# A change to a kernel

A Trainium2 kernel in raw Bass for eight cores. Each change is traced through the code before it is run; then its result is given, and at the end why.

## The inputs

From the reference program:

~~~python
kernel_name = 'mk_recurrent_d1_jaxref_1024_0486b5'
def setup_inputs(seed: int = 0):
    np.random.seed(seed)
    _w = jnp.asarray
    def _L0_attn_setup():
        import jax, jax.numpy as jnp
        import numpy as np
        NUM_HEADS = 16
        USE_MASKING = True
        NEG_INF = -1000000000.0
        key = jax.random.key(seed)
        k1, k2 = jax.random.split(key)
        B, S, D = (2, 2048, 1024)
        x = jax.random.normal(k1, (B, S, D), dtype=jnp.float32)
        qkv_weights = jax.random.normal(k2, (D, 3 * D), dtype=jnp.float32) * (1.0 / np.sqrt(D))
        return {'x': x, 'qkv_weights': qkv_weights}
    _L0_attn_in = _L0_attn_setup()
    def _L0_ffn_setup():
        import jax, jax.numpy as jnp
        import numpy as np
        B, S, IN, OUT = (4, 8192, 1024, 1024)
        EPS = 1e-06
        def _xla_quantized_matmul(x2d, weight_q, weight_scale):
            amax = jnp.max(jnp.abs(x2d), axis=-1, keepdims=True)
            x_scale = jnp.maximum(amax, EPS) / 127.0
            x_q = jnp.clip(jnp.round(x2d / x_scale), -128, 127).astype(jnp.int8)
            acc = jax.lax.dot_general(x_q, weight_q, (((1,), (1,)), ((), ())), preferred_element_type=jnp.int32)
            return acc.astype(jnp.float32) * x_scale * weight_scale[None, :]
        key = jax.random.key(seed)
        k1, k2, k3, k4 = jax.random.split(key, 4)
        x = jax.random.normal(k1, (B, S, IN), dtype=jnp.float32)
        weight_q = jax.random.randint(k2, (OUT, IN), -128, 128, dtype=jnp.int32).astype(jnp.int8)
        weight_scale = jax.random.uniform(k3, (OUT,), dtype=jnp.float32, minval=0.001, maxval=0.01)
        bias = jax.random.normal(k4, (OUT,), dtype=jnp.float32) * 0.01
        return {'x': x, 'weight_q': weight_q, 'weight_scale': weight_scale, 'bias': bias}
    _L0_ffn_in = _L0_ffn_setup()
    _d = {
        "L0_attn_x": _L0_attn_in["x"],
        "L0_attn_qkv_weights": _L0_attn_in["qkv_weights"],
        "L0_ffn_weight_q": _L0_ffn_in["weight_q"],
        "L0_ffn_weight_scale": _L0_ffn_in["weight_scale"],
        "L0_ffn_bias": _L0_ffn_in["bias"],
    }
    _x0 = _d["L0_attn_x"]
    _d["L0_attn_x"] = jax.random.normal(jax.random.fold_in(jax.random.key(seed), 1), (4, 4096, 1024), dtype=_x0.dtype)
    del _x0
    return _d
~~~

## The kernel

This version passes the check below. Parts that the changes do not touch are left out, as marked.

~~~python
import numpy as np
import ml_dtypes
import concourse.bass as bass
import concourse.mybir as mybir
from contextlib import ExitStack
from concourse.bass_utils import run_bass_kernel_spmd
F32 = mybir.dt.float32
BF16 = mybir.dt.bfloat16
I8 = mybir.dt.int8
AF = mybir.ActivationFunctionType
ALU = mybir.AluOpType
AX = mybir.AxisListType
D = 1024
DL = 512
NPAIR = 4
NH = 8
TC = 512
EPS_LN = 1e-5
EPS_Q = 1e-6
INV127 = 1.0 / 127.0
MAGIC = 12582912.0
NE = 6
NQ = 5
NX = 6
ORDER = (3, 0, 4, 1, 5, 2, 6, 7)
FFN = (0, 0, 4, 2, 5, 4, 7, 10)
LAG, HOLD = 3, 1
class Plan:
    def __init__(self, NT, NC):
        self.NT, self.NC = NT, NC
        self.seq = []
        self.units = [(c, h, w) for c in ORDER for h in range(NH) for w in range(2 * c + 2)]
        self.group = {(c, h): n for n, (c, h) in enumerate((c, h) for c in ORDER for h in range(NH))}
        self.ends = {}
        for u, (c, h, w) in enumerate(self.units):
            self.ends[c, h] = u
        self.first_part()
        self.second_part()
        self.residuals()
        self.place = {}
        count = {}
        for e in self.seq:
            key = self.ended(e) if e[0] in ("v", "q", "f") else e
            if key is None:
                continue
            for name in (e[0],) + (("gate",) if e[0] in ("gt", "gm", "out") else ()):
                self.place[name, key] = count.get(name, 0)
                count[name] = count.get(name, 0) + 1
        self.banks()
    @staticmethod
    def split(e):
        n = 3 if e[0] == "q" else 2
        return e[:n], e[n:] or None
    def ended(self, e):
        key, part = self.split(e)
        return key if part in (None, (1, 7)) else None
    def banks(self):
        self.bank, self.before = {}, {}
        last, turn = [None] * 4, 0
        for e in self.seq:
            if e[0] not in ("tr", "v", "q", "xt", "f"):
                continue
            key, part = self.split(e)
            if e[0] == "tr":
                at = (e[1] % 2,)
            elif e[0] in ("v", "q") and part is None:
                turn = 1 - turn
                at = (turn + 2 if key in self.soon else turn,)
            elif part in (None, (0, 0)):
                at = (0, 1)
            else:
                continue
            self.bank[key] = at[0]
            self.before[key] = sorted({last[b] for b in at if last[b]}, key=str)
            for b in at:
                last[b] = key
    def at(self, *key):
        return self.place[key[0], key]
    def pieces(self, u):
        c, h, w = self.units[u]
        if w < 2 * c:
            return ((2 * w, 0, 0), (2 * w + 1, 0, 512))
        if w == 2 * c:
            return ((4 * c, 0, 0), (4 * c + 3, 384, 128))
        return ((4 * c + 1, 128, 0), (4 * c + 2, 256, 256))
    def gate(self, *key):
        return self.place["gate", key]
    def token(self, n):
        return 4 * ORDER[n // 4 - 1] + n % 4
    def residuals(self):
        seq, self.added = [], []
        for e in self.seq:
            seq.append(e)
            if e == self.begun:
                seq.extend((("res", 0), ("res", 1)))
            if e[0] in ("gt", "out"):
                self.added.append(e)
                seq.append(("res", len(self.added) + 1))
        self.seq = [e for e in seq if e[0] != "res" or e[1] < len(self.added)]
    def first_part(self):
# ... lines 101 to 105 left out
        NV = 4 * ORDER[0] + 4
        over = min(NV, 20)
        soon = [(NT - over + over * j // NV, ("v", j)) for j in range(NV)]
        soon += [(max(NT - NPAIR + f, NV - 1), ("q", ORDER[0], f)) for f in range(NPAIR)]
        self.soon = {e for i, e in soon}
# ... lines 111 to 129 left out
    def fillers(self):
        NT, NC, NU = self.NT, self.NC, len(self.units)
        at = {x: n for n, x in enumerate(self.units)}
        groups = []
        def add(e, by, after=-1):
            if e not in self.soon:
                groups.append({"e": e, "w": 0.45 if e[0] == "xt" else 2.0, "by": by, "after": after})
        for m, c in enumerate(ORDER):
            for f in range(NPAIR):
                before = NPAIR * m + f - NQ
                after = self.ends[ORDER[before // NPAIR], 2 * (before % NPAIR) + 1] if before >= 0 else -1
                add(("q", c, f), min(at[c, 2 * f, 0] - 5, at[c, 0, 2 * c + 1] if f else NU), after)
            if c > max(ORDER[:m], default=-1):
                for j in range(4 * max(ORDER[:m], default=-1) + 4, 4 * c + 4):
                    add(("v", j), at[c, 0, j // 2 if j < 4 * c else 2 * c + (j % 4 in (1, 2))] - 12)
        dues = []
        for c, many in zip(ORDER, FFN):
            length = NH * (2 * c + 2) - (16 if c == ORDER[-1] else 0)
            dues += [at[c, 0, 0] + length * (j + 1) // many - 4 for j in range(many)]
        for n, by in enumerate(dues):
            add(("xt", n), by - 6)
            add(("f", n), by, self.ends[self.token(n) // 4, NH - 1] + LAG if n >= 4 else -1)
        groups.sort(key=lambda g: g["by"])
        return groups
    def second_part(self):
        NT, NC, units, seq = self.NT, self.NC, self.units, self.seq
        NU = len(units)
        room = [1.0 if w < 2 * c else 0.2 for c, h, w in units]
        groups = self.fillers()
        have = set(self.soon)
        open_group = []
        later = []
        gated = set()
        outs = []
        now = {"u": -1, "end": -9, "steps": 0}
        def fire(item):
# ... lines 166 to 176 left out
            if kind == "pq":
                after(99, 2, "xtq", n)
        def after(steps, upto, kind, n):
            later.append((now["steps"] + steps, now["u"] + upto, (kind, n)))
        def later_due():
            for item in list(later):
                if item in later and (item[0] <= now["steps"] or item[1] <= now["u"]):
                    fire(item)
        def all_later(kinds):
            while any(it[2][0] in kinds for it in later):
                fire(next(it for it in later if it[2][0] in kinds))
        def flush():
            while outs and len(gated) == 4:
                seq.append(("out", outs.pop(0)))
        def prepare(n):
            if n + 1 < NT:
                after(0, 1, "pl", n + 1)
            if n < NT:
                after(0, 1, "pn", n)
                after(3, 4, "pm", n)
                after(10, 7, "pq", n)
        def begin(g):
            groups.remove(g)
            e = g["e"]
            if e[0] != "xt":
                open_group.extend(e + (half, k) for half in (0, 1) for k in range(8))
            else:
                all_later(("pl", "pn", "pm", "pq"))
                seq.append(e)
                now["end"] = now["u"]
                prepare(e[1] + 1)
        def step():
            e = open_group.pop(0)
            key, part = self.split(e)
            if e[0] == "f" and part == (0, 7):
                all_later(("th", "gate"))
            seq.append(e)
            now["steps"] += 1
            if part == (1, 7):
                have.add(key)
                now["end"] = now["u"]
                if e[0] == "f":
                    after(2, 4, "th", e[1])
                    after(6, 7, "gate", e[1])
        def pace(u):
            most = 0.0
            w = 0.125 * len(open_group)
            r, v = 0.0, u
            for g in groups:
                while v < g["by"] and v < NU:
                    r += room[v]
                    v += 1
                w += g["w"]
                most = max(most, w / max(r, 0.5))
            return most
        def may(g, u):
            if g["e"][0] in ("xt", "f"):
                first = next(h for h in groups if h["e"][0] in ("xt", "f"))
                if first is not g or g["e"][0] == "xt" and any(
                        it[2][0] in ("pq", "xtq") for it in later):
                    return False
            if now["end"] > u - 2:
                return False
            return g["after"] < u
        def demand(e):
            while e not in have:
                if open_group:
                    step()
                else:
                    begin(next(g for g in groups if g["e"] == e))
        def av(u):
            c, h, w = units[u]
            if h == 0:
                for jb, o, base in self.pieces(u):
                    demand(("v", jb))
            seq.append(("av", u))
            if w == 2 * c + 1:
                for f in range(NPAIR):
                    demand(("q", c, f))
                seq.append(("no", self.group[c, h]))
                if c == ORDER[-1] and h % 2:
                    outs.append(h // 2)
                    flush()
# ... lines 260 to 262 left out
        pend = []
        credit = 0.0
        for u, (c, h, w) in enumerate(units):
            now["u"] = u
            demand(("q", c, h // 2))
            seq.append(("sc", u))
            pend.append(u)
            while len(pend) > LAG and not (units[pend[0]][2] == 0 and len(pend) <= LAG + HOLD):
                av(pend.pop(0))
            credit += room[u] * pace(u)
            held = any(units[v][2] == 2 * units[v][0] + 1 for v in pend[:1])
            if not held:
                later_due()
            while credit > 0.0:
                if open_group:
                    credit -= 0.125
                    step()
                    if not held:
                        later_due()
                    continue
# ... lines 283 to 299 left out
def build_program(S=4096):
    NT = S // 128
    NC = S // TC
    G = S // 64
    plan = Plan(NT, NC)
    units = plan.units
    chunk_head = {n: ch for ch, n in plan.group.items()}
    nc = bass.Bass("TRN2", target_bir_lowering=False)
    x_h = nc.dram_tensor("x", [S, D], F32, kind="ExternalInput").ap()
    xr_h = nc.dram_tensor("xr", [S, DL], F32, kind="ExternalInput").ap()
    wq_h = nc.dram_tensor("wq", [D, DL], F32, kind="ExternalInput").ap()
    wk_h = nc.dram_tensor("wk", [D, DL], F32, kind="ExternalInput").ap()
    wv_h = nc.dram_tensor("wv", [D, DL], F32, kind="ExternalInput").ap()
    w8_h = nc.dram_tensor("w8", [D, DL], I8, kind="ExternalInput").ap()
    wsc_h = nc.dram_tensor("wsc", [DL], F32, kind="ExternalInput").ap()
    bia_h = nc.dram_tensor("bia", [DL], F32, kind="ExternalInput").ap()
    idb_h = nc.dram_tensor("idb", [128, 128], BF16, kind="ExternalInput").ap()
    out_h = nc.dram_tensor("out", [S, DL], F32, kind="ExternalOutput").ap()
    stack = ExitStack()
    def sb(name, shape, dt, st=stack):
        return st.enter_context(nc.sbuf_tensor(name, shape, dt))
    def ps(name, shape, dt):
        return stack.enter_context(nc.psum_tensor(name, shape, dt))
    def sem(name):
        return stack.enter_context(nc.semaphore(name))
    kT = sb("kT", [128, 4 * G, 64], BF16)
    v_aug = sb("v_aug", [128, NT, 8, 65], BF16)
# ... lines 327 to 330 left out
    idb = sb("idb_s", [128, 128], BF16)
# ... lines 332 to 339 left out
    xsc = sb("xsc", [128, NT], F32)
    linv = [sb(f"linv{i}", [128, 4], F32) for i in range(2)]
    wscB = sb("wscB", [128, DL], F32)
# ... lines 343 to 351 left out
    eT = [sb(f"eT{i}", [128, 1024], BF16) for i in range(NE)]
    x2 = [sb(f"x2_{i}", [128, D], F32) for i in range(2)]
    xqb = sb("xqb", [128, D], BF16)
    xqT = [sb(f"xqT{i}", [128, 8, 128], BF16) for i in range(2)]
    gB = sb("gB", [128, 4, DL], BF16)
    oS = [sb(f"oS{i}", [128, 4, 65], F32) for i in range(2)]
    z1 = sb("z1", [128, DL], F32)
    th = sb("th", [128, DL], F32)
    xres = [sb(f"xres{i}", [128, 512], F32) for i in range(2)]
    att = [xnT[:, c, :, :].rearrange("p k n -> p (k n)").bitcast(F32).rearrange(
        "p (t n) -> p t n", t=4) for c in range(NC)]
    sT = [ps(f"sT{i}", [128, 1024], F32) for i in range(2)]
    O = ps("O", [128, 2, 512], F32)
    pm = ps("pm", [128, 2, 512], F32)
    pmb = pm[:].bitcast(BF16)
    s_wk = [sem(f"wk_in{j}") for j in range(4)]
    s_wv, s_wq, s_w8 = (sem(n) for n in ("wv_in", "wq_in", "w8_in"))
    s_wkc = [sem("act_wk"), sem("pool_wk")]
    s_cst, s_id, s_st = sem("const_in"), sem("ident_in"), sem("out_at")
    s_x = [sem(f"x_in{i}") for i in range(NX)]
# ... lines 372 to 378 left out
    s_tr, s_xT, s_k, s_sca = sem("pe_tr"), sem("act_xnT"), sem("pe_k"), sem("dve_scatter")
    s_v, s_q, s_xt, s_f = (sem("pe_" + n) for n in ("v", "q", "xt", "ffn"))
    s_vev, s_qev, s_xqT, s_fev = (sem("dve_" + n) for n in ("v", "q", "xqT", "z"))
    s_pn, s_pmx, s_pq1, s_pq = sem("pool_xn"), sem("dve_max"), sem("dve_quant1"), sem("dve_quant")
    s_z, s_th, s_gt1, s_gate = sem("pool_z"), sem("act_tanh"), sem("dve_gate1"), sem("dve_gate")
    s_sc, s_exp, s_msk, s_av = sem("pe_scores"), sem("act_exp"), sem("pool_mask"), sem("pe_av")
    s_O, s_li, s_att, s_res = sem("dve_O"), sem("dve_linv"), sem("dve_att"), sem("pool_out")
    s_half1 = sem("pe_half")
    def weights(dst, src):
        return dict(out=dst[:], in_=src.rearrange("(kk p) f -> p kk f", p=128))
    def rows(h, c, P):
        return h[TC * c:TC * c + TC, 128 * P:128 * P + 128].rearrange("(t p) d -> p t d", p=128)
    def qplace(c, f):
        n = NPAIR * ORDER.index(c) + f
        return n % NQ, n // NQ
    def out_of_bank(key):
        return {"tr": s_xT, "v": s_vev, "q": s_qev, "xt": s_xqT, "f": s_fev}[key[0]], plan.at(*key) + 1
# ... lines 396 to 399 left out
    def staged(j):
        return wkst[j // 2][:, 2 * (j % 2):2 * (j % 2) + 2, :]
    def psum(key):
        b = plan.bank[key]
        return O[:, b - 2, :] if b >= 2 else pm[:, b, :]
    def sync_program(s):
        for e in plan.seq:
            if e[0] == "wk":
                for j in range(4):
                    s.dma_start(out=staged(j), in_=wk_h[256 * j:256 * j + 256, :].rearrange(
                        "(kk p) f -> p kk f", p=128)).then_inc(s_wk[j], 16)
            elif e[0] == "load":
                i = e[1]
                if i >= NX:
                    s.wait_ge(s_xn[i % 2], (i - NX) // 2 + 1)
                s.dma_start(out=xst[i % NX][:], in_=x_h[128 * i:128 * i + 128, :]).then_inc(s_x[i % NX], 16)
            elif e[0] == "pl":
                n, i = e[1], plan.token(e[1])
                if n < 2:
                    s.wait_ge(s_k, NT)
                else:
                    s.wait_ge(s_pq, n - 1)
                s.dma_start(out=x2[n % 2][:], in_=x_h[128 * i:128 * i + 128, :]).then_inc(s_x2[n % 2], 16)
            elif e[0] == "res":
                m = e[1]
                src, n = plan.added[m]
                if m >= 2:
                    s.wait_ge(s_res, m - 1)
                if src == "gt":
                    i = plan.token(n)
                    s.dma_start(out=xres[m % 2][:], in_=xr_h[128 * i:128 * i + 128, :]).then_inc(s_xr[m % 2], 16)
                else:
                    s.dma_start(out=xres[m % 2][:].rearrange("p (t d) -> p t d", t=4),
                                in_=rows(xr_h, ORDER[-1], n)).then_inc(s_xr[m % 2], 16)
            elif e[0] == "q" and plan.ended(e):
                c, f = e[1:3]
                p, n = qplace(c, f)
                s.wait_ge(s_qev, plan.at("q", c, f) + 1)
                for r in (0, 64):
                    s.dma_start(out=qT[64 - r:128 - r, 1, p, :], in_=qT[r:r + 64, 0, p, :]).then_inc(s_qsw[p], 16)
            elif e[0] == "gt":
                i = plan.token(e[1])
                s.wait_ge(s_res, plan.added.index(e) + 1)
                s.dma_start(out=out_h[128 * i:128 * i + 128, :], in_=att[i // 4][:, i % 4, :]).then_inc(s_st, 16)
            elif e[0] == "out":
                c, P = ORDER[-1], e[1]
                s.wait_ge(s_res, plan.added.index(e) + 1)
                s.dma_start(out=rows(out_h, c, P), in_=att[c][:, :, 128 * P:128 * P + 128]).then_inc(s_st, 16)
        s.wait_ge(s_st, 16 * NT)
    def pool_program(g):
        g.memset(nhalf[:], -0.5).then_inc(s_half, 1)
        for e in plan.seq:
# ... lines 452 to 484 left out
                g.wait_ge(s_x2[n % 2], 16 * (n // 2 + 1))
                g.tensor_scalar(x2[n % 2][:], x2[n % 2][:], rstd[:, i:i + 1], nmr[:, i:i + 1],
                                ALU.mult, ALU.add).then_inc(s_pn, 1)
            elif e[0] == "f" and e[2:] == (1, 7):
                g.wait_ge(s_fev, e[1] + 1)
                g.tensor_tensor(z1[:], z1[:], biaB[:], ALU.add).then_inc(s_z, 1)
            elif e[0] == "sc" and e[1] in masked:
                u = e[1]
                (jb, o, base), (jb2, o2, base2) = plan.pieces(u)
                apart = base2 + o2 - base - o
                dg = eT[u % NE][:, base + o:base + o + 2 * apart].rearrange(
                    "p (b n) -> p b n", b=2)[:, :, 0:128]
                g.wait_ge(s_exp, u + 1)
                g.affine_select(dg, dg, [[0, 2], [1, 128]], ALU.is_ge, 0.0, base=0,
                                channel_multiplier=-1).then_inc(s_msk, 1)
            elif e[0] in ("gt", "out"):
# ... lines 501 to 507 left out
                g.wait_ge(s_xr[m % 2], 16 * (m // 2 + 1))
                g.wait_ge(s_gate, plan.gate(*e) + 1)
                g.tensor_tensor(a, a, r, ALU.add).then_inc(s_res, 1)
    def vector_program(v):
        v.memset(v_aug[:, :, :, 64:65], 2.0).then_inc(s_ones, 1)
        for e in plan.seq:
            if e[0] == "stats":
# ... lines 515 to 527 left out
            elif e[0] == "pm":
                n = e[1]
                col = slice(n, n + 1)
                v.wait_ge(s_pn, n + 1)
                v.reduce_max(amx[:, col], x2[n % 2][:], AX.X, apply_absolute_value=True).then_inc(s_pmx, 1)
                v.wait_ge(s_pmx, 4 * n + 1)
                v.tensor_scalar_max(amx[:, col], amx[:, col], EPS_Q).then_inc(s_pmx, 1)
                v.wait_ge(s_pmx, 4 * n + 2)
                v.tensor_scalar_mul(xsc[:, col], amx[:, col], INV127)
                v.reciprocal(qinv[:, col], amx[:, col]).then_inc(s_pmx, 1)
                v.wait_ge(s_pmx, 4 * n + 3)
                v.tensor_scalar_mul(qinv[:, col], qinv[:, col], 127.0).then_inc(s_pmx, 1)
            elif e[0] == "pq":
# ... lines 541 to 545 left out
                if n >= 1:
                    v.wait_ge(s_xt, n)
                v.tensor_scalar_sub(xqb[:], x2[n % 2][:], MAGIC).then_inc(s_pq, 1)
            elif e[0] == "xt":
                n = e[1]
                v.wait_ge(s_xt, n + 1)
                v.tensor_copy(xqT[n % 2][:].rearrange("p k (r t) -> p r k t", r=2),
                              pmb[:, :, 0:512].rearrange("p r (k t) -> p r k t", k=8)).then_inc(s_xqT, 1)
            elif e[0] == "v" and plan.ended(e):
                key, part = plan.split(e)
                i = e[1]
                v.wait_ge(s_v, plan.at(*key) + 1)
                if part is None:
                    v.tensor_copy(v_aug[:, i, :, 0:64], psum(key).rearrange(
                        "p (h e) -> p h e", h=8)).then_inc(s_vev, 1)
                else:
                    v.tensor_copy(v_aug[:, i, :, 0:64].rearrange("p (g h) e -> p g h e", g=2),
                                  pm[:, :, 0:256].rearrange("p g (h e) -> p g h e", h=4)).then_inc(s_vev, 1)
            elif e[0] == "q" and plan.ended(e):
                key, part = plan.split(e)
                to = qT[:, 0, qplace(*key[1:])[0], :]
                v.wait_ge(s_q, plan.at(*key) + 1)
                if part is None:
                    v.tensor_copy(to, psum(key)).then_inc(s_qev, 1)
                else:
                    v.tensor_copy(to.rearrange("p (g n) -> p g n", g=2), pm[:, :, 0:256]).then_inc(s_qev, 1)
            elif e[0] == "f" and plan.ended(e):
                n = e[1]
                v.wait_ge(s_f, n + 1)
                if n == 0:
                    v.wait_ge(s_cst, 32)
                else:
                    v.wait_ge(s_gate, plan.gate("gt" if n > 4 else "gm", n - 1) + 1)
                v.scalar_tensor_tensor(z1[:].rearrange("p (g n) -> p g n", g=2), pm[:, :, 0:256],
                                       xsc[:, n:n + 1], wscB[:].rearrange("p (g n) -> p g n", g=2),
                                       ALU.mult, ALU.mult).then_inc(s_fev, 1)
            elif e[0] == "gt":
                n, i = e[1], plan.token(e[1])
                c, j = i // 4, i % 4
                v.wait_ge(s_th, n + 1)
                v.scalar_tensor_tensor(th[:], th[:], 1.0, z1[:], ALU.add, ALU.mult).then_inc(s_gt1, 1)
                v.wait_ge(s_gt1, plan.at(*e) + 1)
                v.wait_ge(s_att, plan.group[c, NH - 1] + 1)
                v.tensor_tensor(att[c][:, j, :], att[c][:, j, :], th[:], ALU.mult).then_inc(s_gate, 1)
            elif e[0] == "gm":
                n = e[1]
# ... lines 592 to 594 left out
            elif e[0] == "no":
                n = e[1]
                c, h = chunk_head[n]
                v.wait_ge(s_av, plan.ends[c, h] + 1)
                v.reduce_sum(oS[n % 2][:].rearrange("p t e -> p (t e)"),
                             O[:, :, 0:260].rearrange("p r n -> p n r"), AX.X).then_inc(s_O, 1)
                v.wait_ge(s_O, n + 1)
                v.reciprocal(linv[n % 2][:], oS[n % 2][:, :, 64]).then_inc(s_li, 1)
                v.wait_ge(s_li, n + 1)
                if h == 0:
                    v.wait_ge(s_q, 1 + max(plan.at("q", c, f) for f in range(NPAIR)))
                    v.wait_ge(s_v, 1 + max(plan.at("v", 4 * c + j) for j in range(4)))
                v.tensor_tensor(att[c][:, :, 64 * h:64 * h + 64], oS[n % 2][:, :, 0:64],
                                linv[n % 2][:].unsqueeze(2).to_broadcast([128, 4, 64]),
                                ALU.mult).then_inc(s_att, 1)
            elif e[0] == "out":
                P = e[1]
                a = att[ORDER[-1]][:, :, 128 * P:128 * P + 128]
                v.wait_ge(s_att, plan.group[ORDER[-1], 2 * P + 1] + 1)
                v.wait_ge(s_gate, plan.gate("gm", 3) + 1)
                v.tensor_tensor(a, a, gB[:, :, 128 * P:128 * P + 128], ALU.mult).then_inc(s_gate, 1)
    def scalar_program(a):
        a.dma_start(out=idb[:], in_=idb_h).then_inc(s_id, 16)
        a.wait_ge(s_half, 1)
        a.activation(warm[:], nhalf[:], AF.Identity)
        for e in plan.seq:
            if e[0] == "cast" and e[1] % 2 == 0:
                j = e[1]
                a.wait_ge(s_wk[j], 16)
                a.activation(Wk[:, 2 * j:2 * j + 2, :], staged(j), AF.Copy).then_inc(s_wkc[0], 1)
            elif e[0] == "cst":
                a.dma_start(out=wscB[:], in_=wsc_h.partition_broadcast(128)).then_inc(s_cst, 16)
                a.dma_start(out=biaB[:], in_=bia_h.partition_broadcast(128)).then_inc(s_cst, 16)
            elif e[0] == "norm" and e[1] % 2 == 0:
# ... lines 629 to 632 left out
                a.activation(xnb[i % 3][:], xst[i % NX][:], AF.Identity, bias=nmr[:, i:i + 1],
                             scale=rstd[:, i:i + 1]).then_inc(s_xn[0], 1)
            elif e[0] == "tr":
                i = e[1]
                c, j = i // 4, i % 4
                a.wait_ge(s_tr, i + 1)
                a.activation(xnT[:, c, :, 128 * j:128 * j + 128],
                             pmb[:, i % 2, :].rearrange("p (k f) -> p k f", k=8),
                             AF.Copy).then_inc(s_xT, 1)
            elif e[0] == "th":
                i = e[1]
                a.wait_ge(s_z, i + 1)
                a.activation(th[:], z1[:], AF.Tanh, scale=0.5).then_inc(s_th, 1)
            elif e[0] == "sc":
                u = e[1]
                (jb, o, base), (jb2, o2, base2) = plan.pieces(u)
                used = slice(base + o, base2 + 512)
                a.wait_ge(s_sc, u + 1)
                a.activation(eT[u % NE][:, used], sT[u % 2][:, used], AF.Exp, scale=0.125).then_inc(s_exp, 1)
    def tensor_program(t):
        def wait_out(key):
            sem_out, count = out_of_bank(key)
            t.wait_ge(sem_out, count)
        def bank_free(key):
            for x in plan.before[key]:
                wait_out(x)
        def half_rows(part, group, left, right, done):
            half, k = part
            if half == 1 and k == 0:
                t.wait_ge(s_half1, 2 * group + 2)
            for r in (0, 1):
                g = r ^ half
                ins = t.matmul(pm[:, g, 0:256], left[64 * r:64 * r + 64],
                               right[64 * r:64 * r + 64, 256 * g:256 * g + 256],
                               start=(half == 0 and k == 0), stop=(half == 1 and k == 7),
                               skip_group_check=True)
                if half == 0 and k == 7:
                    ins.then_inc(s_half1, 1)
            if half == 1 and k == 7:
                ins.then_inc(done, 1)
        halves = 0
        exps = 0
        for e in plan.seq:
            if e[0] == "tr":
                i = e[1]
                pv = pmb[:, i % 2, :]
                if i == 0:
                    t.wait_ge(s_id, 16)
                bank_free(e)
                t.wait_ge(s_xn[i % 2], i // 2 + 1)
                for k in range(8):
                    ins = t.transpose(pv[:, 128 * k:128 * k + 128],
                                      xnb[i % 3][:, 128 * k:128 * k + 128], idb[:])
                ins.then_inc(s_tr, 1)
            elif e[0] == "kk":
                i = e[1]
                c, j = i // 4, i % 4
                if i >= 4:
                    t.wait_ge(s_sca, i - 3)
                t.wait_ge(s_xT, i + 1)
                for m in (0, 1):
                    for k in range(8):
                        if i == 0 and m == 0 and k % 2 == 0:
                            t.wait_ge(s_wkc[k // 2 % 2], k // 4 + 1)
                        for h in (0, 1):
                            ins = t.matmul(
                                kbank(i)[64 * h:64 * h + 64, 256 * m:256 * m + 256],
                                xnT[:, c, k, 128 * j + 64 * m:128 * j + 64 * m + 64],
                                Wk[:, k, 256 * h:256 * h + 256], start=(k == 0), stop=(k == 7))
                ins.then_inc(s_k, 1)
            elif e[0] == "xt":
                n = e[1]
                bank_free(e)
                t.wait_ge(s_pq, n + 1)
                for k in range(8):
                    for r in (0, 1):
                        ins = t.transpose(pmb[:, r, 64 * k:64 * k + 64],
                                          xqb[64 * r:64 * r + 64, 128 * k:128 * k + 128],
                                          idb[64 * r:64 * r + 64, 64 * r:64 * r + 64])
                ins.then_inc(s_xt, 1)
            elif e[0] in ("v", "q", "f"):
                key, part = plan.split(e)
                if part in (None, (0, 0)):
                    bank_free(key)
                    if key == ("v", 0):
                        t.wait_ge(s_wv, 16)
                    elif key == ("q", ORDER[0], 0):
                        t.wait_ge(s_wq, 16)
                    elif e[0] == "f":
                        if e[1] == 0:
                            t.wait_ge(s_w8, 16)
                        wait_out(("xt", e[1]))
                    halves += part is not None
                if e[0] == "v":
                    i = e[1]
                    operands = [(xnT[:, i // 4, k, 128 * (i % 4):128 * (i % 4) + 128], Wv[:, k, :])
                                for k in range(8)]
                elif e[0] == "q":
                    c, f = key[1:]
                    operands = [(Wq[:, k, 128 * f:128 * f + 128], xnT[:, c, k, :]) for k in range(8)]
                else:
                    operands = [(xqT[e[1] % 2][:, k, :], w8s[:, k, :]) for k in range(8)]
                done = {"v": s_v, "q": s_q, "f": s_f}[e[0]]
                if part is None:
                    for k, (left, right) in enumerate(operands):
                        ins = t.matmul(psum(key), left, right, start=(k == 0), stop=(k == 7))
                    ins.then_inc(done, 1)
                else:
                    half_rows(part, halves - 1, *operands[part[1]], done)
            elif e[0] == "sc":
                u = e[1]
                c, h, w = units[u]
                p, n = qplace(c, h // 2)
                if u == 0:
                    t.wait_ge(s_sca, NT)
                if u >= 2 and u - 1 > exps:
                    t.wait_ge(s_exp, u - 1)
                    exps = u - 1
                if w == 0 and h % 2 == 0:
                    t.wait_ge(s_qsw[p], 32 * n + 32)
                for jb, o, base in plan.pieces(u):
                    r = jb % 2
                    at = 32 * h + 2 * (jb // 2)
                    ins = t.matmul(sT[u % 2][:, base + o:base + 512],
                                   kT[64 * r:64 * r + 64, at:at + 2, :].rearrange("p a m -> p (a m)"),
                                   qT[64 * r:64 * r + 64, int(r != h % 2), p, o:512], start=True, stop=True)
                ins.then_inc(s_sc, 1)
            elif e[0] == "av":
                u = e[1]
# ... lines 762 to 764 left out
                elif u + 1 > exps:
                    t.wait_ge(s_exp, u + 1)
                    exps = u + 1
                if u == 0:
                    t.wait_ge(s_ones, 1)
                    for key in sorted(plan.soon):
                        wait_out(key)
                elif w == 0:
                    t.wait_ge(s_O, plan.group[c, h])
                if h == 0:
                    t.wait_ge(s_vev, 1 + max(plan.at("v", jb) for jb, o, base in plan.pieces(u)))
                for jb, o, base in plan.pieces(u):
                    for it in range(o // 128, 4):
                        for r in (0, 1):
                            ins = t.matmul(
                                O[:, r, 65 * it:65 * it + 65],
                                eT[u % NE][64 * r:64 * r + 64, base + 128 * it:base + 128 * it + 128],
                                v_aug[64 * r:64 * r + 64, jb, h, :],
                                start=(jb == 0 and it == 0), stop=(jb == 4 * c + min(it, 2)),
                                skip_group_check=True)
                ins.then_inc(s_av, 1)
    def kbank(i):
        return sT[i // 2 % 2][:, 512 * (i % 2):512 * (i % 2) + 512]
    with nc.Block() as block:
        @block.sync
        def _(s):
            sync_program(s)
        @block.gpsimd
        def _(g):
            pool_program(g)
        @block.vector
        def _(v):
            vector_program(v)
        @block.scalar
        def _(s):
            scalar_program(s)
        @block.tensor
        def _(t):
            tensor_program(t)
    stack.close()
    return nc
_NC_CACHE = {}
def _get_nc(S):
    if S not in _NC_CACHE:
        _NC_CACHE[S] = build_program(S)
    return _NC_CACHE[S]
def kernel(L0_attn_x, L0_attn_qkv_weights, L0_ffn_weight_q, L0_ffn_weight_scale,
           L0_ffn_bias):
    x = np.asarray(L0_attn_x)
    W = np.asarray(L0_attn_qkv_weights)
# ... lines 815 to 817 left out
    B, S, D_ = x.shape
# ... lines 819 to 823 left out
        b, half = c // 2, c % 2
# ... lines 825 to 840 left out
        b, half = c // 2, c % 2
# ... lines 842 to 844 left out
~~~

## The check

Each version is built for the chip and then run in the instruction-level simulator with its race detector on. The run must end, and the outputs must be finite and agree with the reference within bounds. A version can fail by a data race, a semaphore race, a deadlock, NaN or inf, wrong values, a read of memory that it has not written, or a refusal by the build. The simulator fills memory that was never written with NaN and refuses most reads of bytes that still belong to an earlier tile.

## Change 1, to the kernel above

~~~diff
--- before.py
+++ after.py
@@ -19,12 +19,13 @@
 EPS_Q = 1e-6
 INV127 = 1.0 / 127.0
 MAGIC = 12582912.0
-NE = 6
+NE = 7
+NS = 3
 NQ = 5
 NX = 6
 ORDER = (3, 0, 4, 1, 5, 2, 6, 7)
 FFN = (0, 0, 4, 2, 5, 4, 7, 10)
-LAG, HOLD = 3, 1
+LAG, HOLD = 3, 2
 class Plan:
     def __init__(self, NT, NC):
         self.NT, self.NC = NT, NC
@@ -50,10 +51,10 @@
     @staticmethod
     def split(e):
         n = 3 if e[0] == "q" else 2
-        return e[:n], e[n:] or None
+        return e[:n], e[n] if len(e) > n else None
     def ended(self, e):
         key, part = self.split(e)
-        return key if part in (None, (1, 7)) else None
+        return key if part in (None, 7) else None
     def banks(self):
         self.bank, self.before = {}, {}
         last, turn = [None] * 4, 0
@@ -62,18 +63,17 @@
                 continue
             key, part = self.split(e)
             if e[0] == "tr":
-                at = (e[1] % 2,)
-            elif e[0] in ("v", "q") and part is None:
+                b = e[1] % 2
+            elif part is None and e[0] != "xt":
                 turn = 1 - turn
-                at = (turn + 2 if key in self.soon else turn,)
-            elif part in (None, (0, 0)):
-                at = (0, 1)
+                b = turn + 2
+            elif part in (None, 0):
+                b = 0
             else:
                 continue
-            self.bank[key] = at[0]
-            self.before[key] = sorted({last[b] for b in at if last[b]}, key=str)
-            for b in at:
-                last[b] = key
+            self.bank[key] = b
+            self.before[key] = [last[b]] if last[b] else []
+            last[b] = key
     def at(self, *key):
         return self.place[key[0], key]
     def pieces(self, u):
@@ -133,7 +133,7 @@
         groups = []
         def add(e, by, after=-1):
             if e not in self.soon:
-                groups.append({"e": e, "w": 0.45 if e[0] == "xt" else 2.0, "by": by, "after": after})
+                groups.append({"e": e, "w": 0.45 if e[0] == "xt" else 1.76, "by": by, "after": after})
         for m, c in enumerate(ORDER):
             for f in range(NPAIR):
                 before = NPAIR * m + f - NQ
@@ -154,7 +154,7 @@
     def second_part(self):
         NT, NC, units, seq = self.NT, self.NC, self.units, self.seq
         NU = len(units)
-        room = [1.0 if w < 2 * c else 0.2 for c, h, w in units]
+        room = [1.0 if w < 2 * c else 0.6 for c, h, w in units]
         groups = self.fillers()
         have = set(self.soon)
         open_group = []
@@ -193,13 +193,13 @@
                 after(0, 1, "pl", n + 1)
             if n < NT:
                 after(0, 1, "pn", n)
-                after(3, 4, "pm", n)
-                after(10, 7, "pq", n)
+                after(2, 4, "pm", n)
+                after(5, 7, "pq", n)
         def begin(g):
             groups.remove(g)
             e = g["e"]
             if e[0] != "xt":
-                open_group.extend(e + (half, k) for half in (0, 1) for k in range(8))
+                open_group.extend(e + (k,) for k in range(8))
             else:
                 all_later(("pl", "pn", "pm", "pq"))
                 seq.append(e)
@@ -208,19 +208,19 @@
         def step():
             e = open_group.pop(0)
             key, part = self.split(e)
-            if e[0] == "f" and part == (0, 7):
+            if e[0] == "f" and part == 5:
                 all_later(("th", "gate"))
             seq.append(e)
             now["steps"] += 1
-            if part == (1, 7):
+            if part == 7:
                 have.add(key)
                 now["end"] = now["u"]
                 if e[0] == "f":
-                    after(2, 4, "th", e[1])
-                    after(6, 7, "gate", e[1])
+                    after(1, 4, "th", e[1])
+                    after(3, 7, "gate", e[1])
         def pace(u):
             most = 0.0
-            w = 0.125 * len(open_group)
+            w = 0.22 * len(open_group)
             r, v = 0.0, u
             for g in groups:
                 while v < g["by"] and v < NU:
@@ -267,15 +267,17 @@
             demand(("q", c, h // 2))
             seq.append(("sc", u))
             pend.append(u)
+            credit += room[u] * pace(u)
+            if u % 2 == 0 and u + 1 < NU:
+                continue
             while len(pend) > LAG and not (units[pend[0]][2] == 0 and len(pend) <= LAG + HOLD):
                 av(pend.pop(0))
-            credit += room[u] * pace(u)
-            held = any(units[v][2] == 2 * units[v][0] + 1 for v in pend[:1])
+            held = any(units[v][2] == 2 * units[v][0] + 1 for v in pend[:2])
             if not held:
                 later_due()
             while credit > 0.0:
                 if open_group:
-                    credit -= 0.125
+                    credit -= 0.22
                     step()
                     if not held:
                         later_due()
@@ -354,16 +356,15 @@
     xqb = sb("xqb", [128, D], BF16)
     xqT = [sb(f"xqT{i}", [128, 8, 128], BF16) for i in range(2)]
     gB = sb("gB", [128, 4, DL], BF16)
-    oS = [sb(f"oS{i}", [128, 4, 65], F32) for i in range(2)]
     z1 = sb("z1", [128, DL], F32)
     th = sb("th", [128, DL], F32)
     xres = [sb(f"xres{i}", [128, 512], F32) for i in range(2)]
     att = [xnT[:, c, :, :].rearrange("p k n -> p (k n)").bitcast(F32).rearrange(
         "p (t n) -> p t n", t=4) for c in range(NC)]
-    sT = [ps(f"sT{i}", [128, 1024], F32) for i in range(2)]
-    O = ps("O", [128, 2, 512], F32)
-    pm = ps("pm", [128, 2, 512], F32)
-    pmb = pm[:].bitcast(BF16)
+    sT = [ps(f"sT{i}", [128, 1024], F32) for i in range(NS)]
+    O = ps("O", [128, 512], F32)
+    pm = ps("pm", [128, 512], F32)
+    Ov = O[:, 0:260].rearrange("p (t e) -> p t e", e=65)
     s_wk = [sem(f"wk_in{j}") for j in range(4)]
     s_wv, s_wq, s_w8 = (sem(n) for n in ("wv_in", "wq_in", "w8_in"))
     s_wkc = [sem("act_wk"), sem("pool_wk")]
@@ -382,8 +383,7 @@
     s_pn, s_pmx, s_pq1, s_pq = sem("pool_xn"), sem("dve_max"), sem("dve_quant1"), sem("dve_quant")
     s_z, s_th, s_gt1, s_gate = sem("pool_z"), sem("act_tanh"), sem("dve_gate1"), sem("dve_gate")
     s_sc, s_exp, s_msk, s_av = sem("pe_scores"), sem("act_exp"), sem("pool_mask"), sem("pe_av")
-    s_O, s_li, s_att, s_res = sem("dve_O"), sem("dve_linv"), sem("dve_att"), sem("pool_out")
-    s_half1 = sem("pe_half")
+    s_li, s_att, s_res = sem("dve_linv"), sem("dve_att"), sem("pool_out")
     def weights(dst, src):
         return dict(out=dst[:], in_=src.rearrange("(kk p) f -> p kk f", p=128))
     def rows(h, c, P):
@@ -401,7 +401,9 @@
         return wkst[j // 2][:, 2 * (j % 2):2 * (j % 2) + 2, :]
     def psum(key):
         b = plan.bank[key]
-        return O[:, b - 2, :] if b >= 2 else pm[:, b, :]
+        return (pm[:], O[:], sT[2][:, 0:512], sT[2][:, 512:1024])[b]
+    def transposed(key):
+        return psum(key).bitcast(BF16).rearrange("p (k f) -> p k f", k=8)
     def sync_program(s):
         for e in plan.seq:
             if e[0] == "wk":
@@ -549,26 +551,18 @@
             elif e[0] == "xt":
                 n = e[1]
                 v.wait_ge(s_xt, n + 1)
-                v.tensor_copy(xqT[n % 2][:].rearrange("p k (r t) -> p r k t", r=2),
-                              pmb[:, :, 0:512].rearrange("p r (k t) -> p r k t", k=8)).then_inc(s_xqT, 1)
+                v.tensor_copy(xqT[n % 2][:], transposed(e)).then_inc(s_xqT, 1)
             elif e[0] == "v" and plan.ended(e):
                 key, part = plan.split(e)
                 i = e[1]
                 v.wait_ge(s_v, plan.at(*key) + 1)
-                if part is None:
-                    v.tensor_copy(v_aug[:, i, :, 0:64], psum(key).rearrange(
-                        "p (h e) -> p h e", h=8)).then_inc(s_vev, 1)
-                else:
-                    v.tensor_copy(v_aug[:, i, :, 0:64].rearrange("p (g h) e -> p g h e", g=2),
-                                  pm[:, :, 0:256].rearrange("p g (h e) -> p g h e", h=4)).then_inc(s_vev, 1)
+                v.tensor_copy(v_aug[:, i, :, 0:64], psum(key).rearrange(
+                    "p (h e) -> p h e", h=8)).then_inc(s_vev, 1)
             elif e[0] == "q" and plan.ended(e):
                 key, part = plan.split(e)
                 to = qT[:, 0, qplace(*key[1:])[0], :]
                 v.wait_ge(s_q, plan.at(*key) + 1)
-                if part is None:
-                    v.tensor_copy(to, psum(key)).then_inc(s_qev, 1)
-                else:
-                    v.tensor_copy(to.rearrange("p (g n) -> p g n", g=2), pm[:, :, 0:256]).then_inc(s_qev, 1)
+                v.tensor_copy(to, psum(key)).then_inc(s_qev, 1)
             elif e[0] == "f" and plan.ended(e):
                 n = e[1]
                 v.wait_ge(s_f, n + 1)
@@ -576,8 +570,7 @@
                     v.wait_ge(s_cst, 32)
                 else:
                     v.wait_ge(s_gate, plan.gate("gt" if n > 4 else "gm", n - 1) + 1)
-                v.scalar_tensor_tensor(z1[:].rearrange("p (g n) -> p g n", g=2), pm[:, :, 0:256],
-                                       xsc[:, n:n + 1], wscB[:].rearrange("p (g n) -> p g n", g=2),
+                v.scalar_tensor_tensor(z1[:], psum(("f", n)), xsc[:, n:n + 1], wscB[:],
                                        ALU.mult, ALU.mult).then_inc(s_fev, 1)
             elif e[0] == "gt":
                 n, i = e[1], plan.token(e[1])
@@ -596,15 +589,12 @@
                 n = e[1]
                 c, h = chunk_head[n]
                 v.wait_ge(s_av, plan.ends[c, h] + 1)
-                v.reduce_sum(oS[n % 2][:].rearrange("p t e -> p (t e)"),
-                             O[:, :, 0:260].rearrange("p r n -> p n r"), AX.X).then_inc(s_O, 1)
-                v.wait_ge(s_O, n + 1)
-                v.reciprocal(linv[n % 2][:], oS[n % 2][:, :, 64]).then_inc(s_li, 1)
+                v.reciprocal(linv[n % 2][:], Ov[:, :, 64]).then_inc(s_li, 1)
                 v.wait_ge(s_li, n + 1)
                 if h == 0:
                     v.wait_ge(s_q, 1 + max(plan.at("q", c, f) for f in range(NPAIR)))
                     v.wait_ge(s_v, 1 + max(plan.at("v", 4 * c + j) for j in range(4)))
-                v.tensor_tensor(att[c][:, :, 64 * h:64 * h + 64], oS[n % 2][:, :, 0:64],
+                v.tensor_tensor(att[c][:, :, 64 * h:64 * h + 64], Ov[:, :, 0:64],
                                 linv[n % 2][:].unsqueeze(2).to_broadcast([128, 4, 64]),
                                 ALU.mult).then_inc(s_att, 1)
             elif e[0] == "out":
@@ -637,8 +627,7 @@
                 c, j = i // 4, i % 4
                 a.wait_ge(s_tr, i + 1)
                 a.activation(xnT[:, c, :, 128 * j:128 * j + 128],
-                             pmb[:, i % 2, :].rearrange("p (k f) -> p k f", k=8),
-                             AF.Copy).then_inc(s_xT, 1)
+                             transposed(e), AF.Copy).then_inc(s_xT, 1)
             elif e[0] == "th":
                 i = e[1]
                 a.wait_ge(s_z, i + 1)
@@ -648,7 +637,7 @@
                 (jb, o, base), (jb2, o2, base2) = plan.pieces(u)
                 used = slice(base + o, base2 + 512)
                 a.wait_ge(s_sc, u + 1)
-                a.activation(eT[u % NE][:, used], sT[u % 2][:, used], AF.Exp, scale=0.125).then_inc(s_exp, 1)
+                a.activation(eT[u % NE][:, used], sT[u % NS][:, used], AF.Exp, scale=0.125).then_inc(s_exp, 1)
     def tensor_program(t):
         def wait_out(key):
             sem_out, count = out_of_bank(key)
@@ -656,32 +645,17 @@
         def bank_free(key):
             for x in plan.before[key]:
                 wait_out(x)
-        def half_rows(part, group, left, right, done):
-            half, k = part
-            if half == 1 and k == 0:
-                t.wait_ge(s_half1, 2 * group + 2)
-            for r in (0, 1):
-                g = r ^ half
-                ins = t.matmul(pm[:, g, 0:256], left[64 * r:64 * r + 64],
-                               right[64 * r:64 * r + 64, 256 * g:256 * g + 256],
-                               start=(half == 0 and k == 0), stop=(half == 1 and k == 7),
-                               skip_group_check=True)
-                if half == 0 and k == 7:
-                    ins.then_inc(s_half1, 1)
-            if half == 1 and k == 7:
-                ins.then_inc(done, 1)
-        halves = 0
         exps = 0
         for e in plan.seq:
             if e[0] == "tr":
                 i = e[1]
-                pv = pmb[:, i % 2, :]
+                pv = transposed(e)
                 if i == 0:
                     t.wait_ge(s_id, 16)
                 bank_free(e)
                 t.wait_ge(s_xn[i % 2], i // 2 + 1)
                 for k in range(8):
-                    ins = t.transpose(pv[:, 128 * k:128 * k + 128],
+                    ins = t.transpose(pv[:, k, :],
                                       xnb[i % 3][:, 128 * k:128 * k + 128], idb[:])
                 ins.then_inc(s_tr, 1)
             elif e[0] == "kk":
@@ -705,14 +679,11 @@
                 bank_free(e)
                 t.wait_ge(s_pq, n + 1)
                 for k in range(8):
-                    for r in (0, 1):
-                        ins = t.transpose(pmb[:, r, 64 * k:64 * k + 64],
-                                          xqb[64 * r:64 * r + 64, 128 * k:128 * k + 128],
-                                          idb[64 * r:64 * r + 64, 64 * r:64 * r + 64])
+                    ins = t.transpose(transposed(e)[:, k, :], xqb[:, 128 * k:128 * k + 128], idb[:])
                 ins.then_inc(s_xt, 1)
             elif e[0] in ("v", "q", "f"):
                 key, part = plan.split(e)
-                if part in (None, (0, 0)):
+                if part in (None, 0):
                     bank_free(key)
                     if key == ("v", 0):
                         t.wait_ge(s_wv, 16)
@@ -722,7 +693,6 @@
                         if e[1] == 0:
                             t.wait_ge(s_w8, 16)
                         wait_out(("xt", e[1]))
-                    halves += part is not None
                 if e[0] == "v":
                     i = e[1]
                     operands = [(xnT[:, i // 4, k, 128 * (i % 4):128 * (i % 4) + 128], Wv[:, k, :])
@@ -733,27 +703,28 @@
                 else:
                     operands = [(xqT[e[1] % 2][:, k, :], w8s[:, k, :]) for k in range(8)]
                 done = {"v": s_v, "q": s_q, "f": s_f}[e[0]]
-                if part is None:
-                    for k, (left, right) in enumerate(operands):
-                        ins = t.matmul(psum(key), left, right, start=(k == 0), stop=(k == 7))
+                for k in range(8) if part is None else (part,):
+                    ins = t.matmul(psum(key), *operands[k], start=(k == 0), stop=(k == 7))
+                if plan.ended(e):
                     ins.then_inc(done, 1)
-                else:
-                    half_rows(part, halves - 1, *operands[part[1]], done)
             elif e[0] == "sc":
                 u = e[1]
                 c, h, w = units[u]
                 p, n = qplace(c, h // 2)
                 if u == 0:
                     t.wait_ge(s_sca, NT)
-                if u >= 2 and u - 1 > exps:
-                    t.wait_ge(s_exp, u - 1)
-                    exps = u - 1
+                if u == NS - 1:
+                    for key in sorted(plan.soon):
+                        wait_out(key)
+                if u >= NS and u - NS + 1 > exps:
+                    t.wait_ge(s_exp, u - NS + 1)
+                    exps = u - NS + 1
                 if w == 0 and h % 2 == 0:
                     t.wait_ge(s_qsw[p], 32 * n + 32)
                 for jb, o, base in plan.pieces(u):
                     r = jb % 2
                     at = 32 * h + 2 * (jb // 2)
-                    ins = t.matmul(sT[u % 2][:, base + o:base + 512],
+                    ins = t.matmul(sT[u % NS][:, base + o:base + 512],
                                    kT[64 * r:64 * r + 64, at:at + 2, :].rearrange("p a m -> p (a m)"),
                                    qT[64 * r:64 * r + 64, int(r != h % 2), p, o:512], start=True, stop=True)
                 ins.then_inc(s_sc, 1)
@@ -767,21 +738,16 @@
                     exps = u + 1
                 if u == 0:
                     t.wait_ge(s_ones, 1)
-                    for key in sorted(plan.soon):
-                        wait_out(key)
                 elif w == 0:
-                    t.wait_ge(s_O, plan.group[c, h])
+                    t.wait_ge(s_att, plan.group[c, h])
                 if h == 0:
                     t.wait_ge(s_vev, 1 + max(plan.at("v", jb) for jb, o, base in plan.pieces(u)))
                 for jb, o, base in plan.pieces(u):
                     for it in range(o // 128, 4):
-                        for r in (0, 1):
-                            ins = t.matmul(
-                                O[:, r, 65 * it:65 * it + 65],
-                                eT[u % NE][64 * r:64 * r + 64, base + 128 * it:base + 128 * it + 128],
-                                v_aug[64 * r:64 * r + 64, jb, h, :],
-                                start=(jb == 0 and it == 0), stop=(jb == 4 * c + min(it, 2)),
-                                skip_group_check=True)
+                        ins = t.matmul(O[:, 65 * it:65 * it + 65],
+                                       eT[u % NE][:, base + 128 * it:base + 128 * it + 128],
+                                       v_aug[:, jb, h, :], start=(jb == 0 and it == 0),
+                                       stop=(jb == 4 * c + min(it, 2)), skip_group_check=True)
                 ins.then_inc(s_av, 1)
     def kbank(i):
         return sT[i // 2 % 2][:, 512 * (i % 2):512 * (i % 2) + 512]
~~~

### Trace

1. The diff, hunk by hunk.
   - Constants: NE 6→7 (eT ring), new NS=3 (sT ring), HOLD 1→2.
   - `split`/`ended`: the part of an event becomes one integer 0..7, and the last part is `7` instead of `(1, 7)`.
   - `banks`: tr on bank i%2, whole v/q on banks 2/3, xt and split v/q/f on bank 0.
   - `fillers`, `room`, `prepare`, `begin`, `step`, `pace`: weights and delays; groups become eight events `e + (k,)`.
   - Unit loop: av work only after odd u.
   - Allocation: oS removed, sT×3, O and pm one bank each, view Ov; s_O and s_half1 removed.
   - `psum`, new `transposed`; evictions of xt, v, q, f; "no" reads O directly.
   - ACT: tr eviction, exp index u%NS.
   - PE: `half_rows` removed, full 128-row matmuls and transposes, new waits in sc and av.

2. PSUM space. sT is 3 × 4 KiB, O is 2 KiB and pm is 2 KiB, together 16 KiB per partition, or 8 banks. The Trainium skill's PSUM page gives 8 banks of 2 KiB, so it fits exactly. SBUF gains one eT of 2048 bytes and loses two oS of 1040 bytes, a net loss of 32 bytes.

3. Does tr on bank 1 (O) collide with the first av? tr 31 writes O and ACT evicts it with s_xT=32. PE ran `t.wait_ge(s_xT, i + 1)` at kk 31, and sc(0) waits s_sca ≥ 32, which follows it. The first av comes later on PE, so O is free. For pm, the first bank-0 group finds `last[0]` = tr 30 and waits through `bank_free`.

4. The soon v/q groups sit in sT[2]. sc(0) and sc(1) use sT[0] and sT[1], which kk used through `kbank`, and sc(0) waits s_sca ≥ NT. sc(2) is the first to write sT[2], and `if u == NS - 1` waits for every soon eviction. sc(3) then needs exp 0: `wait_ge(s_exp, u - NS + 1)` = 1. A middle trip, u=300, waits s_exp ≥ 298, so exp 297 (same slot, 297%3=0=300%3) has finished. Last, u=575 waits 573, so exp 572 is done. The ring holds.

5. Is eT overwritten before av reads it? ACT waits only s_sc, so av(u-7) must precede sc(u) on PE. After an odd u0 at most LAG+HOLD = 5 units are pending, u0-4..u0. sc(u0+1) needs av(u0-6) and sc(u0+2) needs av(u0-5); both have left pend. The tensor engine page says matmuls complete in program order, so s_sc covers those reads. NE=7 is enough.

6. Single-bank O. The first matmul of a head has jb=0 and it=0 and carries start, which clears the bank's bits; the other three column ranges then overwrite at their first touch. For c=0, w=0, the pieces are (0,0,0) and (3,384,128), again jb 0 first. The "no" event now reads Ov twice: the reciprocal, then the tensor_tensor that increments s_att. The next head's w=0 av waits `s_att >= group[c, h]`, which is after the second read. The tensor_tensor has one PSUM input, Ov, and linv in SBUF, which the PSUM page allows. `wait_ge(s_li, n + 1)` orders the same-engine read of linv.

7. Could DVE meet a gt before the "no" it needs? f(n) for n ≥ 4 may begin when `ends + 3 < u`. Ends are odd since every head has 2c+2 units. At u = ends+4 (odd) the while loop pops the end unit: for c=0 the pending list is six long, above 5, so its w=0 unit goes too. av and "no" come before the fillers in that iteration, so the order is kept.

8. Event shapes and readers of them. `begin` now makes ("f", n, 0) to ("f", n, 7). `split` gives key ("f", n) and part 7 for the last; `ended` returns the key there, so `place` counts each once. PE increments s_f under `if plan.ended(e)`. DVE evicts under `e[0] == "f" and plan.ended(e)`, writes z1 and increments s_fev. SP's q branch also uses `plan.ended(e)`. There is a further reader, in `pool_program`: `elif e[0] == "f" and e[2:] == (1, 7):`. Does it still match?

9. It is in no hunk: between the hunk that adds `transposed` and the one at the DVE xt eviction nothing is altered. For the last event of f(0), e = ("f", 0, 7), so e[2:] = (7,). The comparison (7,) == (1, 7) is false, and no other f event has a two-item tail either. Pool therefore never runs `g.tensor_tensor(z1, z1, biaB, ALU.add).then_inc(s_z, 1)`, and that is the only printed increment of s_z.

10. Who waits on s_z? ACT, at the first "th" event: `a.wait_ge(s_z, i + 1)` with i=0 needs 1, and s_z stays 0. The "th" event is emitted: `step` calls `after(1, 4, "th", e[1])` at part 7, and at the latest `all_later(("th", "gate"))` at part 5 of f(1). The body of `fire` is partly left out, but the ACT branch for "th" shows that the events are in seq. Pool's unprinted branches (lines 452 to 484 and 501 to 507) are unchanged; a second s_z increment per f there would have made the count wrong for the passing kernel's waits, so they do not supply one.

11. Consequence. ACT's queue is in order, so every later exp stops behind the th(0) wait. FFN places its first f groups in the third chunk of ORDER, so many units remain. PE then stops at `t.wait_ge(s_exp, u - NS + 1)` or in av, DVE stops at the gate's s_th or at a later s_av, and SP stops waiting for results to store. Nothing can raise s_z.

12. Could something else come first? DVE's z for f(0) waits s_f ≥ 1 and s_cst ≥ 32, and reads pm after the matmuls end. f(1)'s z would wait for s_gate, which never reaches its count, so z1 is not overwritten unsafely. xt transposes write a bf16 view of pm, eight blocks of 128 columns = 2048 bytes, even runs and aligned, with `bank_free` before them. xqb and xqT keep their s_xt and s_pq waits. No race or illegal operand shows in the printed lines before the stall.

13. Weighing. The ring sizes, bank hand-offs and O release all close at quoted lines. The stale Pool test `e[2:] == (1, 7)` removes the only s_z increment on every schedule, so the forecast is that the scalar engine waits for ever at the first tanh and the run deadlocks.

Verdict before the run: it deadlocks (chance of passing: 3 in 100).

### Result

The version deadlocked.

~~~text
DeadlockException: Deadlock detected!
simulate(): machine quiescent with 5 timeline(s) still parked — deadlock:
  Core 0: ACT is stuck at I-2682 (EventSemaphore, just before kernel.py:634): pool_z (Sem152) is 0 and must be >= 1. Nothing found on this core adds to it.
  Core 0: DVE is stuck at I-1402 (EventSemaphore, just before kernel.py:586): act_tanh (Sem153) is 0 and must be >= 1. ACT I-2683 (Activation, kernel.py:634) would add 1, but comes 1 instruction after I-2682, where ACT is stuck; 31 more instructions would add to it.
  Core 0: SP is stuck at I-137 (EventSemaphore, just before kernel.py:441): dve_q (Sem145) is 7 and must be >= 8. DVE I-1405 (TensorCopy, kernel.py:565) would add 1, but comes 3 instructions after I-1402, where DVE is stuck; 24 more instructions would add to it.
  Core 0: PL is stuck at I-675 (EventSemaphore, just before kernel.py:500): act_exp (Sem157) is 52 and must be >= 55. ACT I-2685 (Activation, kernel.py:640) would add 1, but comes 3 instructions after I-2682, where ACT is stuck; 523 more instructions would add to it.
  Core 0: PE is stuck at I-6060 (EventSemaphore, just before kernel.py:727): act_exp (Sem157) is 52 and must be >= 53. ACT I-2685 (Activation, kernel.py:640) would add 1, but comes 3 instructions after I-2682, where ACT is stuck; 523 more instructions would add to it.
~~~

## Trying a fix

Steps 8 to 11 found this fault. The message ties to it: ACT waits for pool_z, which is 0 and must be >= 1, and nothing on the core adds to it; DVE, SP, PL and PE are parked behind ACT. Pool's stale test on `e[2:]` has to follow the integer parts.

~~~diff
--- before.py
+++ after.py
@@ -488,5 +488,5 @@
                 g.tensor_scalar(x2[n % 2][:], x2[n % 2][:], rstd[:, i:i + 1], nmr[:, i:i + 1],
                                 ALU.mult, ALU.add).then_inc(s_pn, 1)
-            elif e[0] == "f" and e[2:] == (1, 7):
+            elif e[0] == "f" and plan.ended(e):
                 g.wait_ge(s_fev, e[1] + 1)
                 g.tensor_tensor(z1[:], z1[:], biaB[:], ALU.add).then_inc(s_z, 1)
~~~

`plan.ended(e)` holds once for each f group, at part 7, so Pool again adds the bias to z1 and raises s_z by one, the count that the tanh waits for. DVE uses the same test for z. The remaining risk is a second fault past the old stall: a ring slot, the release of O, or event order in left-out lines. The traced waits in steps 4 to 7 close, so a pass is likely. Chance of passing: 85 in 100.

The patched version passed the check.

The run confirms that Pool's bias add and its s_z increments are back and that no second fault stood behind the stall in the simulator; the patched version was not run on a chip. The patch cures the fault: the add runs once per f group, as before the change. It gives up no overlap and no part of the change. No other printed line still tests the pair form. No hunk of the change was run alone.

## Why change 1 failed

The rule that decides the case is in the code: a wait for a count needs an increment that some engine reaches. In the passing kernel the parts were (half, k) pairs, so the tail of a group's last event was (1, 7) and Pool's literal test matched it. Nothing but that shared shape protected the line. A chip would hang too, since no instruction raises s_z; this was not run.

The trace in hindsight. Steps 8 to 10 decided it: the stale tail test and the wait that it starves. Two statements in step 11 are false. "FFN places its first f groups in the third chunk of ORDER": those are due points (the first is unit 80 + 20 - 4 = 96), while ACT stopped at tanh 0 with 52 exps done, inside the first chunk's 64 units. "SP stops waiting for results to store": SP is stuck on dve_q, 7 of 8, before a qT copy. Step 10 argued about the left-out Pool lines; "Nothing found on this core adds to it" settles that. Step 11's open choices are settled: PE stands at the scores wait and DVE at act_tanh. Step 11 also left out Pool, which is stuck on act_exp. Steps 4 to 7 found the rings and the release of O in order, and the patched version's pass bears that out.

To carry over. When a change alters the shape of the event tuples that several engine programs read, evaluate every test on those tuples in each program, unedited branches included, and check that each semaphore increment behind such a test is still reached.
